# Context product with residual, layer normalisation and group-routed mixture of experts

A Trainium2 kernel in raw Bass, and a series of changes to it. Each change is traced through the code, then its result is given.

`phase_a` walks 32 token tiles of 128 rows, in four batches of eight, and every engine runs its own step function with several tiles in flight at different lags. In each step the engines quantise the context of the next batch, multiply the quantised tokens of the current batch with the context already prepared, add the residual, normalise, store the row in `tokens` and form router logits. Matrix products split fp32 operands into `hi` and `lo` parts and accumulate three matmuls per block in PSUM banks. Afterwards the vector engine computes the routing, and a tile loop gathers rows, runs the shared and routed experts and adds the results into `out`. Counting semaphores order everything: most waits are a tile number times the increments per tile, and `after` leaves out a wait whose count is a constant of zero or less.

## The inputs

The reference program's inputs, by name, type and shape:

~~~text
x: float32 [4, 1024, 1024]
ctx_2048: float32 [4, 1024, 1024]
L0_ffn_router_w: float32 [1024, 32]
L0_ffn_router_bias: float32 [32]
L0_ffn_w_gate: float32 [32, 1024, 512]
L0_ffn_w_up: float32 [32, 1024, 512]
L0_ffn_w_down: float32 [32, 512, 1024]
L0_ffn_sw_gate: float32 [1024, 1024]
L0_ffn_sw_up: float32 [1024, 1024]
L0_ffn_sw_down: float32 [1024, 1024]
~~~

## The kernel

This version passes the check below. Parts that the changes do not touch are left out, as marked.

~~~python
import concourse.bass as bass
from concourse import mybir
from contextlib import ExitStack
F32 = mybir.dt.float32
F32R = mybir.dt.float32r
BF16 = mybir.dt.bfloat16
I32 = mybir.dt.int32
U32 = mybir.dt.uint32
ALU = mybir.AluOpType
ACT = mybir.ActivationFunctionType
AX_X = mybir.AxisListType.X
RMAX = bass.bass_isa.ReduceOp.max
P = 128
B, S, H = 4, 1024, 1024
T = B * S
TT = T // P
BT = S // P
KB = H // P
E, G, TOPG, TOPK = 32, 8, 4, 8
EG = E // G
I = 512
IB = I // P
SH = 2
LN_EPS, ACT_EPS, W_EPS, FP8_MAX = 1e-5, 1e-4, 1e-6, 448.0
ROUTED_SCALE = 2.5
SHT = SH * TT
RT = (T * TOPK + (P - 1) * E) // P + 1
NT = SHT + RT
LT = NT + 3
NE = SH + E
CH = KB * I
PARTS = 4
CP = CH // PARTS
MT = 3 * P
MAGIC = 1.5 * 2.0 ** 23
LOG2E, LN2_HI, LN2_LO = 1.4426950408889634, 0.693145751953125, 1.42860677e-06
EXP_C = [1.0, 1 / 2, 1 / 6, 1 / 24, 1 / 120, 1 / 720, 1 / 5040]
TAKEN = -3.0e38
ROUTE_STEPS = 20
COUNT_TILE = 14
COUNT_PAIR = COUNT_TILE // 2
assert NT % 2 == 0 and NT <= MT - 1 and IB * H == CH
def xattn_moe_program(nc, x, ctx_in, router_w, router_b, w_gate, w_up, w_down, sw_gate, sw_up, sw_down, out):
    x_rows = x.rearrange("b s h -> (b s) h")
    ctx_rows = ctx_in.rearrange("b s h -> (b s) h")
    tokens = nc.dram_tensor("tokens", [T + P, H], F32, kind="Internal").ap()
    slots = nc.dram_tensor("slots", [P * LT, 2], I32, kind="Internal").ap()
    tile_sets = nc.dram_tensor("tile_sets", [2, MT], I32, kind="Internal").ap()
    with ExitStack() as stack:
        def sb(name, shape, dt=F32):
            return stack.enter_context(nc.sbuf_tensor(name, shape, dt))
        def sem(name):
            return stack.enter_context(nc.semaphore(name))
# ... lines 54 to 98 left out
        bank = [stack.enter_context(nc.psum_tensor(f"bank{n}", [P, 512], F32)) for n in range(8)]
# ... lines 100 to 169 left out
        block = stack.enter_context(nc.Block())
        v3 = lambda ap, a, b: ap.rearrange("p (a b) -> p a b", a=a, b=b)
        ctxT_hi = w_hi.rearrange("p c n -> p (c n)")[:, CH:CH + KB * S].rearrange("p (k n) -> p k n", k=KB)
        ctxT_lo = w_lo.rearrange("p c n -> p (c n)")[:, CH:CH + KB * S].rearrange("p (k n) -> p k n", k=KB)
        wide = lambda n: scr[:, n, :]
        NP = TT * TOPK
        slot_f = scr[:, 4, 0:NP].rearrange("p (i k) -> p i k", k=TOPK)
        slot_rows = scr[:, 4, NP:2 * NP].bitcast(I32)
        picks = scr[:, 4, 2 * NP:4 * NP].bitcast(I32).rearrange("p (n two) -> p n two", two=2)
        slot_i = scr[:, 0, 0:2 * NP].bitcast(I32).rearrange("p (a n) -> p a n", a=2)
        raw_rows = w_raw.rearrange("p c n -> p (c n)").rearrange("p (r n) -> p r n", n=H)
        cin = raw_rows[:, 0:4, :].rearrange("p r n -> p (r n)")
        xin = raw_rows[:, 4:8, :].rearrange("p r n -> p (r n)")
        quot = [raw_rows[:, 8 + n, :] for n in range(2)]
        step = raw_rows[:, 10, :]
        cstep = raw_rows[:, 11, :]
        cq = sel_e
        qT = scr[:, 3:7, :].rearrange("p r n -> p (r n)").bitcast(BF16)
        def ring(buf, t):
            at = ((t.q * 2 + t.off % 4) % 4) * H
            return buf[:, bass.ds(at, H)]
        class At:
            def __init__(self, b, q, off):
                self.bv, self.bo = b
                self.q, self.off = q, off
                self.n = off % 2
            def lag(self, n):
                return At((self.bv, self.bo), self.q, self.off - n)
            def next_batch(self):
                return At((self.bv, self.bo + 1), self.q, self.off)
            def real(self):
                return not isinstance(self.bv, int) or 0 <= self.bo * BT + self.off < TT
            def count(self, per=1, more=0):
                return self.bv * (BT * per) + self.q * (2 * per) + ((self.bo * BT + self.off) * per + more)
            def half(self, per, more=0):
                return self.bv * (BT // 2 * per) + self.q * per + ((self.bo * (BT // 2) + self.off // 2) * per + more)
            def batch(self, per, more=0):
                return self.bv * per + ((self.bo + self.off // BT) * per + more)
            def within(self, per):
                return self.q * (2 * per) + (self.off % BT) * per
        def after(eng, s, n):
            if not isinstance(n, int) or n > 0:
                eng.wait_ge(s, n)
        def phase_a(eng, step_of):
            def batch(b):
                for j in range(4):
                    step_of(At(b, 0, j))
                with eng.Fori(0, 2) as q:
                    step_of(At(b, q, 4))
                    step_of(At(b, q, 5))
            batch((0, -1))
            batch((0, 0))
            with eng.Fori(0, B - 2) as b:
                batch((b, 1))
            batch((0, B - 1))
            for j in range(4):
                step_of(At((0, B), 0, j))
        @block.sync
        def _(sp):
            sp.dma_start(rw[:], router_w.rearrange("(k p) e -> p k e", p=P)).then_inc(s_rw, 16)
            sp.dma_start(bias[:], router_b.partition_broadcast(P)).then_inc(s_rw, 16)
            def loads(t):
                c = t.next_batch()
                if c.real():
# ... lines 234 to 236 left out
                    sp.sem_inc(s_passed)
                    sp.dma_start(ring(cin, c), ctx_rows[bass.ds(c.count(P), P), :]).then_inc(s_cin[c.n], 16)
                if t.real():
                    after(sp, s_x1, t.count(1, -3))
                    sp.sem_inc(s_passed)
                    after(sp, s_xin[t.n], t.half(16))
                    sp.sem_inc(s_passed)
                    sp.dma_start(ring(xin, t), x_rows[bass.ds(t.count(P), P), :]).then_inc(s_xin[t.n], 16)
            phase_a(sp, loads)
            def chunk(c, s):
                return w_raw[:, c, :].rearrange("p (k n) -> p k n", n=s)
            for s in range(SH):
                for c, src in enumerate((sw_gate, sw_up, sw_down)):
                    if s == 0:
                        sp.wait_ge(*((s_cround, TT), (s_x1, TT), (s_qT, 2 * TT))[c])
                    else:
                        sp.wait_ge(s_wlo, PARTS * (3 * (s - 1) + c + 1))
                    if c < 2:
                        sp.dma_start(chunk(c, I), src[:, s * I:(s + 1) * I].rearrange("(k p) n -> p k n", p=P)).then_inc(s_raw[c], 16)
                    else:
                        sp.dma_start(chunk(c, H), src[s * I:(s + 1) * I, :].rearrange("(k p) n -> p k n", p=P)).then_inc(s_raw[c], 16)
            with sp.Fori(0, E) as e:
                for c, src in enumerate((w_gate, w_up, w_down)):
                    sp.wait_ge(s_wlo, e * (3 * PARTS) + PARTS * (3 * (SH - 1) + c + 1))
                    rows = src.rearrange("e k n -> (e k) n")[bass.ds(e * src.shape[1], src.shape[1]), :]
                    sp.dma_start(chunk(c, src.shape[2]), rows.rearrange("(k p) n -> p k n", p=P)).then_inc(s_raw[c], 16)
        @block.gpsimd
        def _(pool):
# ... lines 265 to 286 left out
            pool.affine_select(out=tri[:], in_=tri[:], compare_op=ALU.is_gt, fill=0.0,
                               base=0, pattern=[[1, P]], channel_multiplier=-1).then_inc(s_const, 1)
            pool.dma_start(slots.rearrange("(p t) two -> p (t two)", p=P), scr[:, 1, 0:2 * LT].bitcast(I32)).then_inc(s_init, 16)
            pool.dma_start(tokens[T:T + P, :], wide(0)).then_inc(s_init, 16)
            pool.dma_start(out[T:T + P, :], wide(0)).then_inc(s_init, 16)
            pool.wait_ge(s_init, 48)
            def pool_step(t):
                c = t.next_batch()
                if c.real():
                    pool.wait_ge(s_amax, c.count(1, 1))
                    after(pool, s_cinv, c.count(1, -1))
                    pool.sem_inc(s_passed)
                    pool.partition_all_reduce(amax_all[c.n][:], amax_c[:], P, RMAX).then_inc(s_amax_all, 1)
                c = c.lag(1)
                if c.real():
                    row = ring(cin, c)
                    pool.wait_ge(s_cstep, c.count(1, 1))
                    pool.sem_inc(s_passed)
                    pool.tensor_tensor(row, row, cstep, ALU.add).then_inc(s_csum, 1)
                    pool.wait_ge(s_csum, c.count(1, 1))
                    after(pool, s_cT, c.count(1))
                    pool.sem_inc(s_passed)
                    pool.tensor_tensor(cq[:], row, cstep, ALU.subtract).then_inc(s_cround, 1)
                z = t.lag(3)
                if z.real():
                    pool.wait_ge(s_norm, z.count(1, 1))
                    pool.sem_inc(s_passed)
                    pool.dma_start(tokens[bass.ds(z.count(P), P), :], wide(1)).then_inc(s_norm_st, 16)
                if t.real():
                    pool.wait_ge(s_scaled, t.count(1, 1))
                    pool.tensor_tensor(quot[t.n], quot[t.n], step, ALU.add).then_inc(s_zq, 1)
                    pool.wait_ge(s_zq, t.count(1, 1))
                    pool.tensor_tensor(quot[t.n], quot[t.n], step, ALU.subtract).then_inc(s_round, 1)
                z = t.lag(2)
                if z.real():
                    pool.wait_ge(s_x1, z.count(1, 1))
# ... lines 323 to 325 left out
            slot_tiles = slots.rearrange("(p t) two -> p t two", p=P)
            def load_idx(dst, t, done):
                pool.dma_start(dst[:], slot_tiles[:, bass.ds(t, 1), :].rearrange("p t two -> p (t two)")).then_inc(done, 16)
            def gather(n):
                pool.indirect_dma_start(out=row_in_t[n], out_offset=None, in_=tokens[:, :],
                                        in_offset=bass.IndirectOffsetOnAxis(ap=idx_g[n][:, 0:1].bitcast(U32), axis=0)).then_inc(s_gath[n], 16)
            def tile_step(it, n):
                pool.wait_ge(s_idx_g[n], it * 16 + 32)
# ... lines 334 to 348 left out
                pool.indirect_dma_start(out=out[:, :], out_offset=bass.IndirectOffsetOnAxis(ap=idx_s[n][:, 0:1].bitcast(U32), axis=0),
                                        in_=row_out_t[n], in_offset=None, compute_op=ALU.add).then_inc(s_add[n], 16)
                pool.wait_ge(s_add[n], it * 16 + 16)
                pool.sem_inc(s_passed)
# ... lines 353 to 375 left out
            with pool.Fori(0, TT // 2) as i:
                for h in range(2):
                    after(pool, s_slot_st, i * (32 * TOPK) + h * (16 * TOPK))
                    pool.tensor_copy(stage_rows[:], slot_rows[:, bass.ds(i * (2 * TOPK) + h * TOPK, TOPK)]).then_inc(s_stage, 1)
                    pool.tensor_copy(stage_picks[:], picks.rearrange("p n two -> p (n two)")[:, bass.ds(i * (4 * TOPK) + h * (2 * TOPK), 2 * TOPK)]).then_inc(s_stage, 1)
                    pool.wait_ge(s_stage, i * 4 + (2 * h + 2))
                    pool.sem_inc(s_passed)
                    for k in range(TOPK):
                        pool.indirect_dma_start(out=slots[:, :], out_offset=bass.IndirectOffsetOnAxis(ap=stage_rows[:, k:k + 1].bitcast(U32), axis=0),
                                                in_=stage_picks[:, 2 * k:2 * k + 2], in_offset=None).then_inc(s_slot_st, 16)
                    tile_step(i + first, h)
            with pool.Fori(first + TT // 2, SHT // 2 - 2) as it:
# ... lines 388 to 394 left out
                        tile_step(it, n)
            for s, more in ((s_add[0], 0), (s_add[1], 0), (s_idx_g[0], 32), (s_idx_g[1], 16), (s_idx_s[0], 16), (s_idx_s[1], 16), (s_gath[0], 16), (s_gath[1], 16)):
                pool.wait_ge(s, pairs * 16 + more)
                pool.sem_inc(s_passed)
        @block.scalar
        def _(act):
            def root(k, t):
                act.wait_ge(s_var[k], t.count(1, 1))
                act.activation(sd[k][:], sm[k][:, 0:1], ACT.Sqrt).then_inc(s_sqrt[k], 1)
            def context_hi(t, h):
                after(act, s_prod, t.batch(2 * BT, h - 1))
                after(act, s_cqT, t.batch(BT, BT // 2 * (h + 1)))
                for k in range(KB):
                    for i in range(4 * h, 4 * h + 4):
                        ins = act.activation(ctxT_hi[:, k, i * P:(i + 1) * P], qT[:, (i * KB + k) * P:(i * KB + k + 1) * P],
                                             ACT.Copy, scale=cscale[:, i * KB + k:i * KB + k + 1])
                    ins.then_inc(s_chi, 1)
            def context_quotient(c):
                if c.real():
                    act.wait_ge(s_cinv, c.count(1, 1))
                    for k in range(KB):
                        part = ring(cin, c)[:, k * P:(k + 1) * P]
                        ins = act.activation(part, part, ACT.Copy, scale=cinv[:, 1, k:k + 1])
                    ins.then_inc(s_cquot, 1)
            def act_step(t):
                c = t.next_batch()
                if t.real():
                    root(0, t)
                z = t.lag(3)
                if z.real():
                    act.wait_ge(s_root, z.count(1, 1))
                    after(act, s_norm_st, z.count(16))
                    after(act, s_nT, z.count(2))
                    act.activation(wide(1), row_out_t[z.n], ACT.Identity, bias=sm[1][:, 5:6], scale=sm[1][:, 4:5]).then_inc(s_norm, 1)
                if c.off != 0:
                    context_quotient(c)
                z = t.lag(1)
                if z.real():
                    after(act, s_prod, z.count(2))
                    for h in range(2):
                        act.wait_ge(s_qT, z.count(2, h + 1))
                        act.activation(xT_hi[:, 4 * h:4 * h + 4, :], v3(bank[h][:], 4, P), ACT.Copy).then_inc(s_qhi, 1)
                z = t.lag(4)
                if z.real():
                    act.wait_ge(s_logit, z.count(1, 1))
                    act.activation(wide(0)[:, bass.ds(z.count(E), E)], bank[4][:, 0:E], ACT.Copy).then_inc(s_logit_s, 1)
                z = t.lag(3)
                if z.real():
                    after(act, s_logit, z.count(1))
                    for h in range(2):
                        act.wait_ge(s_nT, z.count(2, h + 1))
                        act.activation(wide(2)[:, h * 512:(h + 1) * 512], bank[2 + h][:], ACT.Copy).then_inc(s_nTs, 1)
                z = c.lag(2)
                if z.real():
                    act.wait_ge(s_cT, z.count(1, 1))
                    after(act, s_clo, z.batch(2 * KB))
                    act.activation(qT[:, bass.ds(z.within(H), H)], bank[5][:].bitcast(BF16), ACT.Copy).then_inc(s_cqT, 1)
                if t.real() and t.off == 1:
                    context_hi(t, 1)
                z = t.lag(2)
                if z.real():
                    root(1, z)
                if t.real():
                    act.wait_ge(s_round, t.count(1, 1))
                    for k in range(KB):
                        ins = act.activation(quot[t.n][:, k * P:(k + 1) * P], quot[t.n][:, k * P:(k + 1) * P], ACT.Copy, scale=qscale[t.n][:, 2, k:k + 1])
                    ins.then_inc(s_back, 1)
                if t.real() and t.off == 0:
                    context_hi(t, 0)
                if c.off == 0:
                    context_quotient(c)
            phase_a(act, act_step)
            def split_hi(c, loaded):
                act.wait_ge(s_raw[c], loaded)
                for s in range(PARTS):
                    part = slice(s * CP, (s + 1) * CP)
                    act.activation(w_hi[:, c, part], w_raw[:, c, part], ACT.Copy).then_inc(s_whi, 1)
            def gathered_hi(k):
                for c in range(2):
                    act.wait_ge(s_xT, k * 2 + (c + 1))
                    act.activation(xT_hi[:, 4 * c:4 * c + 4, :], v3(bank[c][:], 4, P), ACT.Copy).then_inc(s_xhi, 1)
            split_hi(0, 16)
            act.wait_ge(s_prod, 2 * TT)
            for c in (1, 2):
                split_hi(c, 16)
            gathered_hi(0)
            def tile(it, n):
                t = it * 2 + n
                last = act.value_load(tile_row[0:1, 1, bass.ds(t, 1)], min_val=0, max_val=1)
                set_no = act.value_load(tile_row[0:1, 0, bass.ds(t, 1)], min_val=0, max_val=NE - 1)
                act.wait_ge(s_gate, t + 1)
                act.wait_ge(s_h, t * 2)
                act.activation(silu[:], bank[2][:], ACT.Silu).then_inc(s_silu, 1)
                with act.If(last > 0):
                    split_hi(0, set_no * 16 + 32)
                for u in range(2):
                    act.wait_ge(s_hT, t * 2 + (u + 1))
                    act.activation(hT_hi[:, 2 * u:2 * u + 2, :], v3(bank[5][:, 0:256], 2, P), ACT.Copy).then_inc(s_hhi, 1)
                act.wait_ge(s_up, t * 2 + 2)
                gathered_hi(t + 1)
# ... lines 495 to 518 left out
        def _(v):
            chain = [None, 0, 0]
            def start(s, before):
                chain[:] = [s, before, 0]
            def link(ins):
                chain[2] += 1
                ins.then_inc(chain[0], 1)
                v.wait_ge(chain[0], chain[1] + chain[2])
            def moments(src, k):
                v.bn_stats(stats[k][:, 0, :], src[:, 0:512])
                link(v.bn_stats(stats[k][:, 1, :], src[:, 512:1024]))
                v.sem_inc(s_passed)
                link(v.bn_aggr(mv[k][:], stats[k].rearrange("p a b -> p (a b)")))
                v.tensor_scalar(sm[k][:, 0:1], mv[k][:, 1:2], LN_EPS, None, ALU.add).then_inc(s_var[k], 1)
            def inverse_root(k):
                m = sm[k]
                link(v.reciprocal(m[:, 1:2], sd[k][:]))
                link(v.scalar_tensor_tensor(m[:, 2:3], m[:, 1:2], m[:, 0:1], m[:, 1:2], ALU.mult, ALU.mult))
                link(v.tensor_scalar(m[:, 3:4], m[:, 2:3], -0.5, 1.5, ALU.mult, ALU.add))
                link(v.tensor_tensor(m[:, 4:5], m[:, 3:4], m[:, 1:2], ALU.mult))
            def rounding_step(dst, src):
                link(v.tensor_scalar(dst.bitcast(U32), src.bitcast(U32), 0x7F800000, None, ALU.bitwise_and))
                return v.tensor_scalar(dst, dst, 2.0 ** -6, 1.5 * 2.0 ** 20, ALU.max, ALU.mult)
            K_CS, K_C, K_Q, K_P, K_R = 1, 2, 13, 2, 4
            def context_lo(t, h):
                for k in range(KB):
                    v.wait_ge(s_chi, t.batch(2 * KB, KB * h + k + 1))
                    for i in range(4 * h, 4 * h + 4):
                        ins = v.scalar_tensor_tensor(ctxT_lo[:, k, i * P:(i + 1) * P], qT[:, (i * KB + k) * P:(i * KB + k + 1) * P],
                                                     cscale[:, i * KB + k:i * KB + k + 1], ctxT_hi[:, k, i * P:(i + 1) * P].bitcast(F32),
                                                     ALU.mult, ALU.subtract)
                    ins.then_inc(s_clo, 1)
            def context_scales(c):
                if c.real():
                    start(s_dve_ctx, c.count(K_C))
                    v.wait_ge(s_amax_all, c.count(1, 1))
                    link(v.tensor_scalar(cinv[:, 0, :], amax_all[c.n][:], W_EPS, None, ALU.max))
                    link(v.reciprocal(cinv[:, 1, :], cinv[:, 0, :]))
                    v.tensor_scalar(cscale[:, bass.ds(c.within(KB), KB)], cinv[:, 0, :], 1.0 / FP8_MAX, None, ALU.mult)
                    v.tensor_scalar(cinv[:, 1, :], cinv[:, 1, :], FP8_MAX, None, ALU.mult).then_inc(s_cinv, 1)
                    assert chain[2] == K_C, chain
            def dve_step(t):
                c = t.next_batch()
                if c.real():
                    v.wait_ge(s_cin[c.n], c.half(16, 16))
                    after(v, s_amax_all, c.count(1))
                    v.tensor_reduce(amax_c[:], v3(ring(cin, c), KB, P), AX_X, ALU.max, apply_absolute_value=True).then_inc(s_amax, 1)
                z = c.lag(1)
                if z.real():
                    start(s_dve_cs, z.count(K_CS))
                    v.wait_ge(s_cquot, z.count(1, 1))
                    after(v, s_cround, z.count(1))
                    rounding_step(cstep, ring(cin, z)).then_inc(s_cstep, 1)
                    assert chain[2] == K_CS, chain
                if t.real():
                    start(s_dve_q, t.count(K_Q))
                    v.wait_ge(s_xin[t.n], t.half(16, 16))
                    moments(ring(xin, t), 0)
                    mine = list(chain)
                if c.off != 0:
                    context_scales(c)
                z = t.lag(3)
                if z.real():
                    start(s_dve_r, z.count(K_R))
                    v.wait_ge(s_sqrt[1], z.count(1, 1))
                    after(v, s_norm, z.count(1))
                    inverse_root(1)
                    v.scalar_tensor_tensor(sm[1][:, 5:6], mv[1][:, 0:1], -1.0, sm[1][:, 4:5], ALU.mult, ALU.mult).then_inc(s_root, 1)
                    assert chain[2] == K_R, chain
                if t.real():
# ... lines 589 to 598 left out
                    link(v.tensor_scalar(qs[:, 2, :], qs[:, 0, :], 1.0 / FP8_MAX, None, ALU.mult))
                    link(v.tensor_tensor(v3(q, KB, P), v3(q, KB, P), qs[:, 1, :].unsqueeze(2).to_broadcast([P, KB, P]), ALU.mult))
                    after(v, s_round, t.count(1))
                    rounding_step(step, q).then_inc(s_scaled, 1)
                    assert chain[2] == K_Q, chain
                z = t.lag(2)
                if z.real():
                    after(v, s_x1_st[z.n], z.half(16))
                    after(v, s_norm, z.count(1, -1))
                    for h in range(2):
                        cols = slice(h * 512, (h + 1) * 512)
                        v.wait_ge(s_prod, z.count(2, h + 1))
                        ins = v.tensor_tensor(row_out_t[z.n][:, cols], bank[6 + h][:], ring(xin, z)[:, cols], ALU.add)
                    ins.then_inc(s_x1, 1)
                y = t.lag(1)
                if y.real():
                    for h in range(2):
                        v.wait_ge(s_qhi, y.count(2, h + 1))
                        v.tensor_tensor(xT_lo[:, 4 * h:4 * h + 4, :], v3(bank[h][:], 4, P),
                                        xT_hi[:, 4 * h:4 * h + 4, :].bitcast(F32), ALU.subtract).then_inc(s_qlo, 1)
                if t.real() and t.off == 1:
                    context_lo(t, 1)
                if z.real():
                    start(s_dve_p, z.count(K_P))
                    v.wait_ge(s_x1, z.count(1, 1))
                    after(v, s_root, z.count(1))
                    moments(row_out_t[z.n], 1)
                    assert chain[2] == K_P, chain
                if t.real() and t.off == 0:
                    context_lo(t, 0)
                if c.off == 0:
                    context_scales(c)
            v.wait_ge(s_const, 18)
            phase_a(v, dve_step)
            def split_lo(c, parts, before):
                for s in parts:
                    part = slice(s * CP, (s + 1) * CP)
                    v.wait_ge(s_whi, before + (c * PARTS + s + 1))
                    v.tensor_tensor(w_lo[:, c, part], w_raw[:, c, part], w_hi[:, c, part].bitcast(F32), ALU.subtract).then_inc(s_wlo, 1)
            def gathered_lo(k):
                for c in range(2):
                    v.wait_ge(s_xhi, k * 2 + (c + 1))
                    v.tensor_tensor(xT_lo[:, 4 * c:4 * c + 4, :], v3(bank[c][:], 4, P),
                                    xT_hi[:, 4 * c:4 * c + 4, :].bitcast(F32), ALU.subtract).then_inc(s_xlo, 1)
            def tile(it, n):
                t = it * 2 + n
                early = isinstance(t, int)
                if not early:
                    last = v.value_load(tile_row[0:1, 1, bass.ds(t, 1)], min_val=0, max_val=1)
                    set_no = v.value_load(tile_row[0:1, 0, bass.ds(t, 1)], min_val=0, max_val=NE - 1)
                    with v.If(last > 0):
                        split_lo(0, range(0, PARTS // 2), set_no * (3 * PARTS) + 3 * PARTS)
                v.wait_ge(s_silu, t + 1)
                for u in range(2):
                    cols = slice(256 * u, 256 * u + 256)
                    v.wait_ge(s_up, t * 2 + (u + 1))
                    v.tensor_tensor(hid[:, cols], bank[3 + u][:, 0:256], silu[:, cols], ALU.mult).then_inc(s_h, 1)
                    v.wait_ge(s_hhi, t * 2 + (u + 1))
                    v.tensor_tensor(hT_lo[:, 2 * u:2 * u + 2, :], v3(bank[5][:, 0:256], 2, P),
                                    hT_hi[:, 2 * u:2 * u + 2, :].bitcast(F32), ALU.subtract).then_inc(s_hlo, 1)
                gathered_lo(t + 1)
                if not early:
# ... lines 661 to 669 left out
            def scores_1():
                start(s_dve, 0)
                v.wait_ge(s_logit_s, TT)
                v.wait_ge(s_rw, 32)
                v.wait_ge(s_norm_st, 16 * TT)
                link(v.tensor_scalar(wide(0), wide(0), -80.0, 80.0, ALU.max, ALU.min))
                link(v.tensor_scalar(wide(1), wide(0), -LOG2E, MAGIC, ALU.mult, ALU.add))
                link(v.tensor_scalar(wide(1), wide(1), MAGIC, None, ALU.subtract))
                link(v.scalar_tensor_tensor(wide(2), wide(1), -LN2_HI, wide(0), ALU.mult, ALU.subtract))
                link(v.scalar_tensor_tensor(wide(2), wide(1), -LN2_LO, wide(2), ALU.mult, ALU.add))
                link(v.tensor_scalar(wide(3), wide(2), EXP_C[-1], None, ALU.mult))
            def scores_2():
                for coef in EXP_C[-2::-1]:
                    link(v.scalar_tensor_tensor(wide(3), wide(3), coef, wide(2), ALU.add, ALU.mult))
                link(v.tensor_scalar(wide(4).bitcast(I32), wide(1), 127.0, 2.0 ** 23, ALU.add, ALU.mult))
            def scores_3():
                link(v.scalar_tensor_tensor(wide(3), wide(3), 1.0, wide(4), ALU.add, ALU.mult))
                link(v.tensor_scalar(wide(3), wide(3), 1.0, None, ALU.add))
                link(v.reciprocal(wide(0), wide(3)))
# ... lines 689 to 701 left out
            def groups_2():
                gs = q4(2, 3).rearrange("p (i g) -> p i g", g=G)
                pairs = scr[:, 3:5, :].rearrange("p a (i g o) -> p (a i) g o", g=G, o=G)
                for o in range(G):
                    if o > 0:
                        last = v.tensor_tensor(pairs[:, :, 0:o, o], gs[:, :, o].unsqueeze(2).to_broadcast([P, TT, o]), gs[:, :, 0:o], ALU.is_gt)
                    if o < G - 1:
                        last = v.tensor_tensor(pairs[:, :, o + 1:G, o], gs[:, :, o].unsqueeze(2).to_broadcast([P, TT, G - 1 - o]), gs[:, :, o + 1:G], ALU.is_ge)
                link(last)
                link(v.tensor_reduce(q4(2, 0), pairs, AX_X, ALU.add))
                link(v.tensor_scalar(q4(2, 1), q4(2, 0), TOPG - 0.5, None, ALU.is_lt))
            def groups_3():
                keep = q4(2, 1).unsqueeze(2).to_broadcast([P, TT * G, EG])
                link(v.tensor_tensor(wide(3).rearrange("p (q m) -> p q m", m=EG), four, keep, ALU.mult))
                link(v.tensor_scalar(wide(3), wide(3), 0.0, None, ALU.add))
            def largest(first, n):
                before = chain[1] + chain[2]
                with v.Fori(0, n) as i:
                    start(s_dve, i * 4 + before)
                    at = bass.ds(i * E + first * E, E)
                    link(v.tensor_copy(pick[:, 0, :], wide(3)[:, at]))
                    v.sem_inc(s_passed)
                    link(v.max(top8[:], pick[:, 0, :]))
                    v.sem_inc(s_passed)
                    link(v.match_replace(pick[:, 1, :], top8[:], pick[:, 0, :], TAKEN))
                    link(v.tensor_scalar(wide(4)[:, at], pick[:, 1, :], TAKEN, None, ALU.is_equal))
                start(s_dve, before + 4 * n)
            def weights():
                v.tensor_copy(sel_e.rearrange("p (e i) -> p e i", i=TT), tte(4).rearrange("p i e -> p e i")).then_inc(s_sel, 1)
                link(v.tensor_tensor(wide(1), wide(0), wide(4), ALU.mult))
                link(v.tensor_reduce(ef[:, 0, :], tte(1), AX_X, ALU.add))
                link(v.reciprocal(ef[:, 1, :], ef[:, 0, :]))
                link(v.tensor_tensor(tte(1), tte(1), ef[:, 1, :].unsqueeze(2).to_broadcast([P, TT, E]), ALU.mult))
                link(v.tensor_scalar(wide(1), wide(1), ROUTED_SCALE, None, ALU.mult))
                link(v.memset(wide(3), 1.0))
                link(v.memset(tte(3)[:, :, 0:1], 0.0))
            def counts():
                v.wait_ge(s_count, 4)
                for c in range(2):
                    last = v.tensor_copy(wide(2)[:, 512 * c:512 * c + 512], bank[4 + c][:])
                link(last)
                for c in range(2):
                    last = v.tensor_tensor(wide(0)[:, 512 * c:512 * c + 512], bank[2 + c][:], wide(2)[:, 512 * c:512 * c + 512], ALU.subtract)
                last.then_inc(s_counted, 1)
                v.wait_ge(s_counted, 1)
            def places_1():
                link(v.tensor_tensor_scan(wide(2), wide(3), wide(2), 0.0, ALU.mult, ALU.add))
                link(v.tensor_scalar(ei[:], eti(2)[:, :, TT - 1], float(P - 1), None, ALU.add))
                link(v.tensor_scalar(ei[:], ei[:], 7, None, ALU.logical_shift_right))
                link(v.tensor_scalar(ef[:, 2, :], ei[:], 1.0, None, ALU.max))
                link(v.memset(ef[:, 3, :], 1.0))
                link(v.tensor_tensor_scan(ef[:, 4, :], ef[:, 3, :], ef[:, 2, :], 0.0, ALU.mult, ALU.add))
                link(v.tensor_tensor(ef[:, 5, :], ef[:, 4, :], ef[:, 2, :], ALU.subtract))
                link(v.tensor_scalar(ef[:, 6, :], ef[:, 5, :], float(SHT), float(P), ALU.add, ALU.mult))
                link(v.tensor_scalar(ef[:, 7, :], ef[:, 4, :], float(SHT), None, ALU.add))
                link(v.tensor_scalar(pairs_i[:], ef[:, 7, E - 1:E], 1.0, None, ALU.add))
                link(v.tensor_scalar(pairs_i[:], pairs_i[:], 1, None, ALU.logical_shift_right))
            def places_2():
                link(v.tensor_tensor(wide(0), wide(0), wide(2), ALU.add))
                link(v.tensor_tensor(eti(0), eti(0), ef[:, 6, :].unsqueeze(2).to_broadcast([P, E, TT]), ALU.add))
                link(v.tensor_tensor_scan(wide(2), wide(3), wide(4), 0.0, ALU.mult, ALU.add))
                link(v.tensor_tensor(wide(2), wide(2), wide(4), ALU.mult))
            def numbered(ks):
                place = eti(0).rearrange("p e i -> p i e")
                picks_w = picks.bitcast(F32).rearrange("p (i k) two -> p i k two", k=TOPK)
                for k in ks:
                    link(v.scalar_tensor_tensor(tte(3), tte(2), float(k + 1), place, ALU.is_equal, ALU.mult))
                    link(v.tensor_reduce(slot_f[:, :, k], tte(3), AX_X, ALU.add))
                    link(v.scalar_tensor_tensor(tte(3), tte(2), float(k + 1), tte(1), ALU.is_equal, ALU.mult))
                    link(v.tensor_reduce(picks_w[:, :, k, 1], tte(3), AX_X, ALU.add))
            def tables():
# ... lines 773 to 778 left out
                v.tensor_copy(tile_f[:, 0, :], tile_no[:])
                link(v.tensor_scalar(tile_f[:, 1, :], tile_no[:], 1.0, None, ALU.add))
                cmp = lambda d: wide(2 + d)[:, 0:3 * E].rearrange("p (c e) -> p c e", e=E)
                ends = ef[:, 7, :].unsqueeze(1).to_broadcast([P, 3, E])
                for d in range(2):
                    link(v.tensor_tensor(cmp(d), tile_f[:, d, :].unsqueeze(2).to_broadcast([P, 3, E]), ends, ALU.is_ge))
                    link(v.tensor_reduce(tile_c[:, d, :], cmp(d), AX_X, ALU.add))
                    link(v.scalar_tensor_tensor(tile_c[:, d, :], tile_f[:, d, :], float(TT), tile_c[:, d, :], ALU.is_ge, ALU.add))
                    link(v.scalar_tensor_tensor(tile_c[:, d, :], tile_f[:, d, :], float(SHT), tile_c[:, d, :], ALU.is_ge, ALU.add))
                    link(v.tensor_scalar(tile_c[:, d, :], tile_c[:, d, :], float(NE - 1), None, ALU.min))
                v.tensor_copy(set_i[:, 0, :], tile_c[:, 0, :])
                v.tensor_tensor(set_i[:, 1, :], tile_c[:, 1, :], tile_c[:, 0, :], ALU.subtract).then_inc(s_sets, 1)
            split_lo(0, range(PARTS), 0)
            gathered_lo(0)
            scores_1()
            for c in (1, 2):
                split_lo(c, range(PARTS), 0)
            groups = TT // 8
            tile(0, 0)
            scores_2()
            tile(0, 1)
            scores_3()
# ... lines 801 to 832 left out
        def _(pe):
            def transposes(dst, src, c, done):
                for k in range(4):
                    last = pe.transpose(dst[:, k * P:(k + 1) * P], src[:, (4 * c + k) * P:(4 * c + k + 1) * P], ident[:])
                last.then_inc(done, 1)
            def products(dst, xs, ws, first, last):
                pe.matmul(dst, xs[0], ws[0], start=first, stop=False)
                pe.matmul(dst, xs[0], ws[1], start=False, stop=False)
                return pe.matmul(dst, xs[1], ws[0], start=False, stop=last)
            pe.wait_ge(s_const, 18)
            pe.wait_ge(s_rw, 32)
            def pe_step(t):
# ... lines 845 to 863 left out
                if z.real():
                    pe.wait_ge(s_qlo, z.count(2, 2))
                    after(pe, s_x1, z.count(1))
                for h in range(2):
                    if z.real():
                        cols = slice(512 * h, 512 * h + 512)
                        for k in range(KB):
                            pe.wait_ge(s_clo, z.batch(2 * KB, KB * h + k + 1))
                            last = products(bank[6 + h][:], (xT_hi[:, k, :], xT_lo[:, k, :]),
                                            (ctxT_hi[:, k, cols], ctxT_lo[:, k, cols]), k == 0, k == KB - 1)
                        last.then_inc(s_prod, 1)
                    c = t.next_batch().lag(1)
                    if h == 0 and c.real():
                        pe.wait_ge(s_cround, c.count(1, 1))
                        after(pe, s_cqT, c.count(1))
                        for k in range(KB):
                            last = pe.transpose(bank[5][:].bitcast(BF16)[:, k * P:(k + 1) * P], cq[:, k * P:(k + 1) * P], ident_b[:])
                        last.then_inc(s_cT, 1)
            phase_a(pe, pe_step)
            def count_picks():
                pe.wait_ge(s_sel, 1)
                pe.wait_ge(s_hlo, 2 * COUNT_TILE + 2)
                for n, m in ((2, tri), (4, ones)):
                    for c in range(2):
                        pe.matmul(bank[n + c][:], m[:], sel_e[:, 512 * c:512 * c + 512], start=True, stop=True).then_inc(s_count, 1)
                pe.wait_ge(s_counted, 1)
            def gathered(n, k, rows):
                pe.wait_ge(s_gath[n], rows)
                for c in range(2):
                    transposes(bank[c], row_in_t[n], c, s_xT)
            w_of = lambda c, n: tuple(w[:, c, :].rearrange("p (k n) -> p k n", n=n) for w in (w_hi, w_lo))
            pe.wait_ge(s_qlo, 2 * TT)
            gathered(0, 0, 16)
            def tile(it, n):
                t = it * 2 + n
                set_no = pe.value_load(tile_row[0:1, 0, bass.ds(t, 1)], min_val=0, max_val=NE - 1)
                pe.wait_ge(s_xlo, t * 2 + 2)
                pe.wait_ge(s_wlo, set_no * (3 * PARTS) + 1 * PARTS)
                hi, lo = w_of(0, I)
                for k in range(KB):
                    last = products(bank[2][:], (xT_hi[:, k, :], xT_lo[:, k, :]), (hi[:, k, :], lo[:, k, :]), k == 0, k == KB - 1)
                last.then_inc(s_gate, 1)
                pe.wait_ge(s_wlo, set_no * (3 * PARTS) + 2 * PARTS)
                hi, lo = w_of(1, I)
                def hidden(u):
                    pe.wait_ge(s_h, t * 2 + (u + 1))
                    pe.wait_ge(s_hlo, t * 2 + u)
                    for m in range(2):
                        last = pe.transpose(bank[5][:, m * P:(m + 1) * P], hid[:, (2 * u + m) * P:(2 * u + m + 1) * P], ident[:])
                    last.then_inc(s_hT, 1)
# ... lines 914 to 922 left out
                hidden(1)
                pe.wait_ge(s_wlo, set_no * (3 * PARTS) + 3 * PARTS)
                pe.wait_ge(s_y, t * 2)
                hi, lo = w_of(2, H)
# ... lines 927 to 950 left out
_INS = ['x', 'ctx_2048', 'L0_ffn_router_w', 'L0_ffn_router_bias', 'L0_ffn_w_gate', 'L0_ffn_w_up', 'L0_ffn_w_down',
        'L0_ffn_sw_gate', 'L0_ffn_sw_up', 'L0_ffn_sw_down']
def kernel(**inputs):
# ... lines 954 to 959 left out
    for name in _INS:
        a = _np.ascontiguousarray(inputs[name])
        arrays[f"in_{name}_dram"] = a
        args.append(nc.dram_tensor(f"in_{name}_dram", a.shape, _mybir.dt.from_np(a.dtype), kind="ExternalInput").ap())
    args.append(nc.dram_tensor("out_0_dram", (T + P, H), F32, kind="ExternalOutput").ap())
# ... lines 965 to 968 left out
~~~

## The check

Each version is built for the chip and then run in the instruction-level simulator with its race detector on. The run must end, and the outputs must be finite and agree with the reference within bounds. A version can fail by a data race (a PSUM bank conflict among them), a semaphore race, a deadlock, NaN or inf, wrong values, a read of memory that it has not written, or a refusal by the build. The simulator fills memory that was never written with NaN and refuses most reads of bytes that still belong to an earlier tile.

## Change 1, to the kernel above

~~~diff
--- before.py
+++ after.py
@@ -416,8 +416,16 @@
                         part = ring(cin, c)[:, k * P:(k + 1) * P]
                         ins = act.activation(part, part, ACT.Copy, scale=cinv[:, 1, k:k + 1])
                     ins.then_inc(s_cquot, 1)
+            def operand_hi(z):
+                if z.real():
+                    after(act, s_prod, z.count(2))
+                    for h in range(2):
+                        act.wait_ge(s_qT, z.count(2, h + 1))
+                        act.activation(xT_hi[:, 4 * h:4 * h + 4, :], v3(bank[h][:], 4, P), ACT.Copy).then_inc(s_qhi, 1)
             def act_step(t):
                 c = t.next_batch()
+                if t.off == 1:
+                    operand_hi(t.lag(1))
                 if t.real():
                     root(0, t)
                 z = t.lag(3)
@@ -557,8 +565,16 @@
                     v.tensor_scalar(cscale[:, bass.ds(c.within(KB), KB)], cinv[:, 0, :], 1.0 / FP8_MAX, None, ALU.mult)
                     v.tensor_scalar(cinv[:, 1, :], cinv[:, 1, :], FP8_MAX, None, ALU.mult).then_inc(s_cinv, 1)
                     assert chain[2] == K_C, chain
+            def operand_lo(z):
+                if z.real():
+                    for h in range(2):
+                        v.wait_ge(s_qhi, z.count(2, h + 1))
+                        v.tensor_tensor(xT_lo[:, 4 * h:4 * h + 4, :], v3(bank[h][:], 4, P),
+                                        xT_hi[:, 4 * h:4 * h + 4, :].bitcast(F32), ALU.subtract).then_inc(s_qlo, 1)
             def dve_step(t):
                 c = t.next_batch()
+                if t.off == 1:
+                    operand_lo(t.lag(1))
                 if c.real():
                     v.wait_ge(s_cin[c.n], c.half(16, 16))
                     after(v, s_amax_all, c.count(1))
@@ -610,12 +626,8 @@
                         v.wait_ge(s_prod, z.count(2, h + 1))
                         ins = v.tensor_tensor(row_out_t[z.n][:, cols], bank[6 + h][:], ring(xin, z)[:, cols], ALU.add)
                     ins.then_inc(s_x1, 1)
-                y = t.lag(1)
-                if y.real():
-                    for h in range(2):
-                        v.wait_ge(s_qhi, y.count(2, h + 1))
-                        v.tensor_tensor(xT_lo[:, 4 * h:4 * h + 4, :], v3(bank[h][:], 4, P),
-                                        xT_hi[:, 4 * h:4 * h + 4, :].bitcast(F32), ALU.subtract).then_inc(s_qlo, 1)
+                if t.off != 1:
+                    operand_lo(t.lag(1))
                 if t.real() and t.off == 1:
                     context_lo(t, 1)
                 if z.real():
~~~

The change adds `operand_hi`, called first in `act_step` when `t.off == 1`, and turns the vector engine's `xT_lo` block into `operand_lo`, run first in `dve_step` at that offset and at its old place otherwise. Two things are to be checked: whether the waits of `operand_lo` can be met from the head of `dve_step`, and whether `s_qhi` rises by exactly two per token tile.

At offset 1 `operand_lo` handles `t.lag(1)` and waits for `s_qhi` at `z.count(2, h + 1)`, which is 1 and 2 for token tile 0. Both increments come from `operand_hi`, the first call of the scalar step at the same offset, so no other work of that scalar step has to precede them.

The diff adds `operand_hi` to `act_step` and leaves the old block there, from `z = t.lag(1)` to `.then_inc(s_qhi, 1)`. At offset 1 tile 0 is copied into `xT_hi` twice, and `s_qhi` rises by four. The first two increments let `operand_lo` raise `s_qlo` to 2, and `pe.wait_ge(s_qlo, z.count(2, 2))` then releases `products`, which read `xT_hi`. For the second copy `after(act, s_prod, z.count(2))` has count 0 and emits no wait, and `s_qT` at 1 is already met. The waits between the copies, on `s_var[0]` and `s_cinv`, cover no matmul. The second copy therefore overwrites `xT_hi` unordered against those reads.

The surplus also satisfies tile 1's waits for 3 and 4 too early, but that fault lies a tile later.

Verdict: it fails with a data race.

Result: the version failed with a data race.

~~~text
RaceCondition: Single-core race (core 0)
WRITE(xT_hi) without proper synchronization with prior op READ(xT_hi) which is PE instruction #74, but this WRITE is only synchronized with PE instructions through #72.
Prior Instruction I-7796 :  PE Matmult out=[dt.float32@bank6_set:[[512, 128], [1, 512]]] in=[dt.float32r@w_lo_set+4096:[[12288, 128], [1, 512]], dt.float32r@xT_hi_set:[[1024, 128], [1, 128]]] start_tensor_calc=False stop_tensor_calc=False tile_size=(128, 128) tile_position=(0, 0) 
Current Instruction I-1988 : ACT Activation wait:S[s_qT]>=1 out=[dt.float32r@xT_hi_set:[[1024, 128], [1, 512]]] in=[dt.float32@bank0_set:[[512, 128], [1, 512]], 0, 1, 0] func=ActivationFunctionType.Copy  update:S[s_qhi]++1
~~~

## Change 2, to the kernel above

This one passes the check and is taken as given; a later change starts from it.

~~~diff
--- before.py
+++ after.py
@@ -401,6 +401,11 @@
             def root(k, t):
                 act.wait_ge(s_var[k], t.count(1, 1))
                 act.activation(sd[k][:], sm[k][:, 0:1], ACT.Sqrt).then_inc(s_sqrt[k], 1)
+            def split_hi(c, loaded, parts=range(PARTS)):
+                act.wait_ge(s_raw[c], loaded)
+                for s in parts:
+                    part = slice(s * CP, (s + 1) * CP)
+                    act.activation(w_hi[:, c, part], w_raw[:, c, part], ACT.Copy).then_inc(s_whi, 1)
             def context_hi(t, h):
                 after(act, s_prod, t.batch(2 * BT, h - 1))
                 after(act, s_cqT, t.batch(BT, BT // 2 * (h + 1)))
~~~

## Change 3, on top of change 2

~~~diff
--- before.py
+++ after.py
@@ -6,6 +6,7 @@
 BF16 = mybir.dt.bfloat16
 I32 = mybir.dt.int32
 U32 = mybir.dt.uint32
+U16 = mybir.dt.uint16
 ALU = mybir.AluOpType
 ACT = mybir.ActivationFunctionType
 AX_X = mybir.AxisListType.X
@@ -181,8 +182,8 @@
         cin = raw_rows[:, 0:4, :].rearrange("p r n -> p (r n)")
         xin = raw_rows[:, 4:8, :].rearrange("p r n -> p (r n)")
         quot = [raw_rows[:, 8 + n, :] for n in range(2)]
-        step = raw_rows[:, 10, :]
-        cstep = raw_rows[:, 11, :]
+        step = raw_rows[:, 10, 0:H // 2].bitcast(BF16)
+        cstep = raw_rows[:, 11, 0:H // 2].bitcast(BF16)
         cq = sel_e
         qT = scr[:, 3:7, :].rearrange("p r n -> p (r n)").bitcast(BF16)
         def ring(buf, t):
@@ -210,6 +211,8 @@
         def after(eng, s, n):
             if not isinstance(n, int) or n > 0:
                 eng.wait_ge(s, n)
+        def first_batch(c):
+            return isinstance(c.bv, int) and c.bo * BT + c.off < BT
         def phase_a(eng, step_of):
             def batch(b):
                 for j in range(4):
@@ -303,10 +306,11 @@
                     pool.wait_ge(s_cstep, c.count(1, 1))
                     pool.sem_inc(s_passed)
                     pool.tensor_tensor(row, row, cstep, ALU.add).then_inc(s_csum, 1)
-                    pool.wait_ge(s_csum, c.count(1, 1))
-                    after(pool, s_cT, c.count(1))
-                    pool.sem_inc(s_passed)
-                    pool.tensor_tensor(cq[:], row, cstep, ALU.subtract).then_inc(s_cround, 1)
+                    if not first_batch(c):
+                        pool.wait_ge(s_csum, c.count(1, 1))
+                        after(pool, s_cT, c.count(1))
+                        pool.sem_inc(s_passed)
+                        pool.tensor_tensor(cq[:], row, cstep, ALU.subtract).then_inc(s_cround, 1)
                 z = t.lag(3)
                 if z.real():
                     pool.wait_ge(s_norm, z.count(1, 1))
@@ -468,17 +472,13 @@
                     context_hi(t, 0)
                 if c.off == 0:
                     context_quotient(c)
+                if isinstance(t.bv, int) and t.bo == B:
+                    split_hi(0, 16, [t.off])
             phase_a(act, act_step)
-            def split_hi(c, loaded):
-                act.wait_ge(s_raw[c], loaded)
-                for s in range(PARTS):
-                    part = slice(s * CP, (s + 1) * CP)
-                    act.activation(w_hi[:, c, part], w_raw[:, c, part], ACT.Copy).then_inc(s_whi, 1)
             def gathered_hi(k):
                 for c in range(2):
                     act.wait_ge(s_xT, k * 2 + (c + 1))
                     act.activation(xT_hi[:, 4 * c:4 * c + 4, :], v3(bank[c][:], 4, P), ACT.Copy).then_inc(s_xhi, 1)
-            split_hi(0, 16)
             act.wait_ge(s_prod, 2 * TT)
             for c in (1, 2):
                 split_hi(c, 16)
@@ -542,9 +542,15 @@
                 link(v.tensor_scalar(m[:, 3:4], m[:, 2:3], -0.5, 1.5, ALU.mult, ALU.add))
                 link(v.tensor_tensor(m[:, 4:5], m[:, 3:4], m[:, 1:2], ALU.mult))
             def rounding_step(dst, src):
-                link(v.tensor_scalar(dst.bitcast(U32), src.bitcast(U32), 0x7F800000, None, ALU.bitwise_and))
+                upper = src.bitcast(U16).rearrange("p (n two) -> p n two", two=2)[:, :, 1]
+                link(v.tensor_scalar(dst.bitcast(U16), upper, 0x7F80, None, ALU.bitwise_and))
                 return v.tensor_scalar(dst, dst, 2.0 ** -6, 1.5 * 2.0 ** 20, ALU.max, ALU.mult)
             K_CS, K_C, K_Q, K_P, K_R = 1, 2, 13, 2, 4
+            def split_lo(c, parts, before):
+                for s in parts:
+                    part = slice(s * CP, (s + 1) * CP)
+                    v.wait_ge(s_whi, before + (c * PARTS + s + 1))
+                    v.tensor_tensor(w_lo[:, c, part], w_raw[:, c, part], w_hi[:, c, part].bitcast(F32), ALU.subtract).then_inc(s_wlo, 1)
             def context_lo(t, h):
                 for k in range(KB):
                     v.wait_ge(s_chi, t.batch(2 * KB, KB * h + k + 1))
@@ -562,12 +568,19 @@
                     v.tensor_scalar(cscale[:, bass.ds(c.within(KB), KB)], cinv[:, 0, :], 1.0 / FP8_MAX, None, ALU.mult)
                     v.tensor_scalar(cinv[:, 1, :], cinv[:, 1, :], FP8_MAX, None, ALU.mult).then_inc(s_cinv, 1)
                     assert chain[2] == K_C, chain
+            def context_rounded(z):
+                v.wait_ge(s_csum, z.count(1, 1))
+                after(v, s_cT, z.count(1))
+                v.tensor_tensor(cq[:], ring(cin, z), cstep, ALU.subtract).then_inc(s_cround, 1)
             def dve_step(t):
                 c = t.next_batch()
                 if c.real():
                     v.wait_ge(s_cin[c.n], c.half(16, 16))
                     after(v, s_amax_all, c.count(1))
                     v.tensor_reduce(amax_c[:], v3(ring(cin, c), KB, P), AX_X, ALU.max, apply_absolute_value=True).then_inc(s_amax, 1)
+                z = c.lag(2)
+                if z.real() and first_batch(z) and z.off != -1:
+                    context_rounded(z)
                 z = c.lag(1)
                 if z.real():
                     start(s_dve_cs, z.count(K_CS))
@@ -575,6 +588,8 @@
                     after(v, s_cround, z.count(1))
                     rounding_step(cstep, ring(cin, z)).then_inc(s_cstep, 1)
                     assert chain[2] == K_CS, chain
+                    if first_batch(z) and z.off == -1:
+                        context_rounded(z)
                 if t.real():
                     start(s_dve_q, t.count(K_Q))
                     v.wait_ge(s_xin[t.n], t.half(16, 16))
~~~

The change makes `step` and `cstep` bfloat16, moves the first batch's `cq` subtraction from GpSimd to the vector engine, and spreads `split_hi(0, ...)` over the last four scalar steps. Two things are to be checked: whether `rounding_step` yields the same values through 16-bit views, and whether `s_cround` rises once per tile, in tile order, with every wait of `context_rounded` satisfiable where it stands.

`upper` takes element 1 of each 16-bit pair of an fp32 word, its high half. The mask `0x7F800000` has no low bits, and `0x7F80` is its high half. The Trainium skill's page on scalar operands and raw-bit mode says that a uint16 stream is zero-extended and its low 16 bits written back, so the bits are exact. Read as bfloat16 they are zero or a power of two. The maximum with `2.0 ** -6` and the factor `1.5 * 2.0 ** 20` leave two significant bits, which bfloat16 holds.

GpSimd skips the subtraction for tiles 0 to 7. The vector engine runs tiles 0 to 6 at `c.lag(2)` and tile 7, whose `z.off` is -1, at `c.lag(1)`: eight increments in order. Tile j needs `s_csum` at j + 1, which follows `s_cstep` at j + 1 from the previous vector step, or for tile 7 from the line just above. It needs `s_cT` at j, whose transposes wait for `s_cround` at j, already raised, and for `s_cqT` at j - 1, from a scalar step whose vector counts come from earlier vector steps. Each `rounding_step` waits for the subtraction before it. GpSimd's tile 8 waits for `s_cT` at 8, behind `s_cround` at 8.

The spread `split_hi` writes elements 0 to 4095 of `w_hi`, below `ctxT_hi`, which starts at `CH`. Its `s_raw[0]` at 16 needs chunk 0's load, which follows the token loads and `s_cround` at 32, and neither waits on the last four steps.

Verdict: it passes the check.

Result: the version passed the check.

## Change 4, on top of change 3

~~~diff
--- before.py
+++ after.py
@@ -648,13 +648,10 @@
                     context_lo(t, 0)
                 if c.off == 0:
                     context_scales(c)
+                if isinstance(t.bv, int) and t.bo == B:
+                    split_lo(0, [t.off], 0)
             v.wait_ge(s_const, 18)
             phase_a(v, dve_step)
-            def split_lo(c, parts, before):
-                for s in parts:
-                    part = slice(s * CP, (s + 1) * CP)
-                    v.wait_ge(s_whi, before + (c * PARTS + s + 1))
-                    v.tensor_tensor(w_lo[:, c, part], w_raw[:, c, part], w_hi[:, c, part].bitcast(F32), ALU.subtract).then_inc(s_wlo, 1)
             def gathered_lo(k):
                 for c in range(2):
                     v.wait_ge(s_xhi, k * 2 + (c + 1))
@@ -808,7 +805,6 @@
                     link(v.tensor_scalar(tile_c[:, d, :], tile_c[:, d, :], float(NE - 1), None, ALU.min))
                 v.tensor_copy(set_i[:, 0, :], tile_c[:, 0, :])
                 v.tensor_tensor(set_i[:, 1, :], tile_c[:, 1, :], tile_c[:, 0, :], ALU.subtract).then_inc(s_sets, 1)
-            split_lo(0, range(PARTS), 0)
             gathered_lo(0)
             scores_1()
             for c in (1, 2):
~~~

The change moves the first weight chunk's `split_lo` from after `phase_a` into the last four calls of `dve_step`, one part per call. Two things are to be checked: whether each wait on `s_whi` is met by a scalar step that does not itself wait on later vector work, and whether writing `w_lo[:, 0, :]` this early leaves `ctxT_lo` intact for the remaining `products`.

With `t.bo == B`, offset j of `dve_step` waits for `s_whi` at j + 1, which `split_hi(0, 16, [t.off])` raises at the end of `act_step` for the same offset. In front of it the scalar step awaits `s_root` and `s_var[1]`, both raised in that offset's `dve_step` ahead of `split_lo`. The tensor engine's printed vector counts end with `products` of tile 31: `s_qlo` at 64, `s_x1` at 31, `s_clo` at 64. All stand ahead of the split at offset 0. `s_raw[0]` at 16 needs chunk 0's load, which follows the token loads, whose last wait on `s_x1` is for 28, and is released by `s_cround` at 32; both counts are reached before these steps. No circle forms.

`ctxT_lo` is elements `CH` to `CH + KB * S` of the flattened `w_lo`, 4096 to 12287. The four parts of chunk 0 have `CP` = 1024 elements each and cover 0 to 4095, so nothing that `products` still reads is touched. `s_wlo` reaches 4 before chunks 1 and 2 are split, and the next load into chunk 0 waits for that 4.

Verdict: it passes the check.

Result: the version passed the check.

## Change 5, on top of change 3

~~~diff
--- before.py
+++ after.py
@@ -579,7 +579,7 @@
                     after(v, s_amax_all, c.count(1))
                     v.tensor_reduce(amax_c[:], v3(ring(cin, c), KB, P), AX_X, ALU.max, apply_absolute_value=True).then_inc(s_amax, 1)
                 z = c.lag(2)
-                if z.real() and first_batch(z) and z.off != -1:
+                if z.real() and first_batch(z):
                     context_rounded(z)
                 z = c.lag(1)
                 if z.real():
@@ -648,13 +648,10 @@
                     context_lo(t, 0)
                 if c.off == 0:
                     context_scales(c)
+                if isinstance(t.bv, int) and t.bo == B:
+                    split_lo(0, [t.off], 0)
             v.wait_ge(s_const, 18)
             phase_a(v, dve_step)
-            def split_lo(c, parts, before):
-                for s in parts:
-                    part = slice(s * CP, (s + 1) * CP)
-                    v.wait_ge(s_whi, before + (c * PARTS + s + 1))
-                    v.tensor_tensor(w_lo[:, c, part], w_raw[:, c, part], w_hi[:, c, part].bitcast(F32), ALU.subtract).then_inc(s_wlo, 1)
             def gathered_lo(k):
                 for c in range(2):
                     v.wait_ge(s_xhi, k * 2 + (c + 1))
@@ -808,7 +805,6 @@
                     link(v.tensor_scalar(tile_c[:, d, :], tile_c[:, d, :], float(NE - 1), None, ALU.min))
                 v.tensor_copy(set_i[:, 0, :], tile_c[:, 0, :])
                 v.tensor_tensor(set_i[:, 1, :], tile_c[:, 1, :], tile_c[:, 0, :], ALU.subtract).then_inc(s_sets, 1)
-            split_lo(0, range(PARTS), 0)
             gathered_lo(0)
             scores_1()
             for c in (1, 2):
~~~

The change drops the `z.off != -1` condition from the `context_rounded` call at `c.lag(2)` and moves the first chunk's `split_lo` into the last four calls of `dve_step`. Two things are to be checked: whether each part's wait on `s_whi` is met without a cycle between the scalar and vector engines, and whether each first-batch tile writes `cq` and raises `s_cround` exactly once.

`split_lo(0, [t.off], 0)` waits for `s_whi` at `t.off + 1`, raised by `split_hi` at the end of `act_step` for the same offset. The vector counts awaited there, `s_root` and `s_var[1]`, are raised ahead of the split in `dve_step`, so these waits form no circle.

Tiles 0 to 6 reach `context_rounded` once, at `c.lag(2)`. Tile 7 reaches it at offset 0 of batch 0 through `c.lag(1)` with `z.off == -1`, bringing `s_cround` to 8. At offset 1, `c.lag(2)` is tile 7 again, 8 - 1 < 8 holds, and no condition excludes it. `ring` gives row 3 of `cin` to tiles 7 and 11, and one `s_cround` increment per tile marks a row finished. Tile 11's load raises `s_cin[1]` to 96, while the vector engine has waited for `c.half(16, 16)`, 80. The second call waits only for `s_csum` at 8 and `s_cT` at 7, so its read of the row races with that load.

It also rewrites `cq` without waiting for tile 7's transposes. The row is its input and `cq` its output, so the row is met first.

Verdict: it fails with a data race.

Result: the version failed with a data race.

~~~text
RaceCondition: Single-core race (core 0)
READ(w_raw) without proper synchronization with prior op WRITE(w_raw) that updates s_cin1 to 96, but this READ only waited on s_cin1 >= 80. The prior op is SDMA packets on HWDGE queue of SP (qSPDynamicHW) engines 0,1,2,3,4,5,6,7,8,9,10,11,12,13,14,15 (#16 on engine 0).
Prior Instruction I-150 :  SP DMACopy out=[dt.float32@w_raw_set+3072:[[12288, 128], [1, 1024]]] in=[dt.float32@in_ctx_2048_dram_set+1441792:[[1024, 128], [1, 1024]]] queue=qSPDynamicHW mode=Copy oob_is_err=True cce_op=AluOpType.bypass single_packet=False ant_dge_precooked=True  update:S[s_cin1]+=16
[cut]
~~~
